# A change to a kernel

A Trainium2 kernel in raw Bass. Each change is traced through the code before it is run; then its result is given, and at the end why.

## The inputs

From the reference program:

~~~python
kernel_name = 'mk_gnn_preln_d2_gnn_r64_f3a61f'
~~~

The reference program's inputs, by name, type and shape:

~~~text
x: float32 [100000, 64]
src: int32 [50000]
dst: int32 [50000]
edge_attr_64: float32 [50000, 64]
edge_type_32: int32 [50000]
L0_gnn_W1: float32 [64, 128]
L0_gnn_b1: float32 [128]
L0_gnn_W2: float32 [128, 64]
L0_gnn_b2: float32 [64]
L1_gnn_relation_weight: float32 [32, 64, 64]
L1_gnn_res_w1: float32 [64, 64]
L1_gnn_res_w2: float32 [64, 64]
~~~

## The kernel

This version passes the check below. Parts that the changes do not touch are left out, as marked.

~~~python
from contextlib import ExitStack
import concourse.bass as bass
from concourse import mybir
ALU = mybir.AluOpType
ACT = mybir.ActivationFunctionType
AX = mybir.AxisListType
F32 = mybir.dt.float32
F16 = mybir.dt.float16
I32 = mybir.dt.int32
P = 128
N = 100000
E = 50000
D = 64
HID = 128
R = 32
EPS = 1e-5
CB = 32
BROWS = P * CB
NB = -(-N // BROWS)
NPAD = NB * BROWS
# ... lines 21 to 40 left out
QROWS = P * CQ
NQ = -(-N // QROWS)
G_QUADS = NQ // 2 - (NB - 1)
Q_TAIL_P = (N - (NQ - 1) * QROWS) // CQ
# ... lines 45 to 51 left out
def after(eng, sem, value):
    if isinstance(value, int) and value <= 0:
        return
    eng.wait_ge(sem, value)
def known(value, at_least, below):
    return not isinstance(value, int) or at_least <= value < below
# ... lines 58 to 68 left out
def build(nc, x, src, dst, eattr, etype, w1, b1, w2, b2, relw, rw1, rw2, out):
    with ExitStack() as ctx:
# ... lines 71 to 78 left out
        g0_t = nc.dram_tensor("g0_by_node", (NPAD, D), F32).ap()
        g1_t = nc.dram_tensor("g1_by_node", (NQ * QROWS, D), F32).ap()
# ... lines 81 to 126 left out
        stat = sb("stat", [P, 2, 6, CB])
# ... lines 128 to 157 left out
        arena = sb("arena", [P, KE * MW])
# ... lines 159 to 194 left out
        def quad_buffer(k):
            return part(arena, 8 * BW + k * MM, [MM])
# ... lines 197 to 211 left out
        waits_over = {e: sem("waits_over_" + e) for e in ("pool", "sp", "dve")}
# ... lines 213 to 216 left out
        A = sems("a", "rows centered square std g")
        a_in, a_g0 = sem2("a_x_loaded"), sem2("a_g0_stored")
        Q = sems("quad", "turned at h relu u g1 x1")
        q_g0, q_x, q_g1, q_x1 = (sem2("quad_" + k) for k in ("g0_loaded", "x_loaded", "g1_stored", "x1_stored"))
        B = sems("b", "rows centered square std h turned t o low leaky out")
        b_in, b_h, b_out = sem2("b_x1_loaded"), sem2("b_h_stored"), sem2("b_out_stored")
        e1 = sems("e1", "rows centered square std run head a turned at h relu u g1")
# ... lines 224 to 232 left out
        rel = sems("rel", "idx turned ht tr z th q att")
        rel_in, rel_got, rel_sent = ([sem(f"rel_{k}_{n}") for n in range(SB)] for k in ("loaded", "rows_here", "sent"))
        edges_in, soft, soft_pe, soft_exp = sem("edges_loaded"), sem("softmax_steps"), sem("softmax_rows"), sem("weights_ready")
        f = sems("f", "weighted run head rows two turned t o low leaky half out")
# ... lines 237 to 239 left out
        for s, steps, first in ((A, 6, 0), (B, 5, 0), (e1, 8, 0), (e2, 9, 4)):
# ... lines 241 to 243 left out
        ALL_QUADS = 16 * (NQ // 2)
        STORES = [16 * (NB // 2 + 1), 16 * (NB // 2)]
# ... lines 246 to 264 left out
                step(g, g % unroll, g // unroll)
        def over_slots(step, eng):
            for j in range(SB):
                step(j, j, j % 2, 0)
            with eng.Fori(1, NGS // SB) as i:
                for s in range(SB):
                    step(SB * i + s, s, s % 2, i)
            for j in range(NGS // SB * SB, NGS):
                step(j, j % SB, j % 2, j // SB)
        def over_perm(eng, step):
            whole = ETAIL // GT
            s0 = GE - 1 - whole
            assert s0 % 2 == 0
            step(0, 0, 0, "none")
            step(1, 1, 0, "none")
            with eng.Fori(1, s0 // 2) as i:
                step(2 * i, 0, i, "none")
                step(2 * i + 1, 1, i, "none")
            step(s0, 0, s0 // 2, "part")
            step(s0 + 1, 1, s0 // 2, "whole")
            with eng.Fori(s0 // 2 + 1, GE // 2) as i:
                step(2 * i, 0, i, "whole")
                step(2 * i + 1, 1, i, "whole")
        def features_in(u, kind):
            u0 = (GE - 1 - ETAIL // GT) // 2
            return 32 * (u + 1) if kind == "none" else 32 * u0 + 48 * (u + 1 - u0)
        def group(table, g):
            return table.rearrange("(p t) f -> p (t f)", p=P)[:, bass.ds(g * GW, GW)]
        def rows(table, b, parts=P, first=0):
            if isinstance(b, int):
                at = b * BROWS + first * CB
                return table[at:at + parts * CB, :].rearrange("(p c) f -> p (c f)", c=CB)
            return table[bass.ds(b * BROWS, BROWS), :].rearrange("(p c) f -> p (c f)", c=CB)
        def quad_rows(table, n):
            return table[bass.ds(n * QROWS, QROWS), :].rearrange("(p c) f -> p (c f)", c=CQ)
        def move_block(eng, dram, here, b, signal, store):
            parts = [(0, P)]
            if isinstance(b, int) and b == NB - 1 and dram.shape[0] == N:
                parts = [(0, TAIL_SPLIT), (TAIL_SPLIT, TAIL_P)]
            for lo, hi in parts:
                there, mine = rows(dram, b, hi - lo, lo), here[lo:hi, :]
                eng.dma_start(there if store else mine, mine if store else there).then_inc(signal, 16)
        def all_landed(eng, signals, counts):
            for q in range(2):
                eng.wait_ge(signals[q], counts[q] if isinstance(counts, list) else counts)
        @block.sync
        def _(sp):
            count = [0]
            def load(to, of):
                sp.dma_start(to, of).then_inc(loaded, 16)
                count[0] += 1
            def load_edges(tile, vec):
                full = vec[0:EFULL * KE].rearrange("(p t) -> p t", t=KE)
                load(tile[0:ESPLIT, 0:KE], full[0:ESPLIT, :])
                load(tile[ESPLIT:EFULL, 0:KE], full[ESPLIT:EFULL, :])
                load(tile[EFULL:P, 0:ETAIL], vec[EFULL * KE:E].unsqueeze(0))
            sp.wait_ge(filled, 1)
            load_edges(dsti, dst)
            load_edges(tmp_j, etype)
            load_edges(srci, src)
            ctx.enter_context(nc.allow_non_contiguous_dma(reason="one number in each partition"))
            later = dst[KE:EFULL * KE].rearrange("(p t) -> p t", t=KE)
            load(dsti[0:ESPLIT, KE:KE + 1], later[0:ESPLIT, 0:1])
            load(dsti[ESPLIT:EFULL - 1, KE:KE + 1], later[ESPLIT:EFULL - 1, 0:1])
            load(dsti[EFULL - 1:EFULL, KE:KE + 1], dst[EFULL * KE:EFULL * KE + 1].unsqueeze(0))
            load(w1_sb[0:D, :], w1)
            load(w1_sb[D:P, :], w1)
            load(w2_sb[:], w2)
            load(b1_sb[:], b1.unsqueeze(1))
            load(b2_sb[:], b2.partition_broadcast(P))
            load(res_in[0:D, 0:D], rw1)
            load(res_in[D:P, D:P], rw2)
            load(fix_two[0:D, 0:D], rw1)
            load(fix_two[D:P, D:P], rw1)
            assert count[0] == N_LOADS, count[0]
            pads = edge_t[E + 1:EPAD + 1, :].rearrange("(l s) w -> l (s w)", s=2)
            sp.dma_start(pads, zero[0:(EPAD - E) // 2, 0:2 * MW]).then_inc(zeroed, 16)
            rest = x1_t[NQ * QROWS:NPAD, :].rearrange("(p c) f -> p (c f)", p=P)
            sp.dma_start(rest, zero[:, 0:(NPAD - NQ * QROWS) // P * D]).then_inc(zeroed, 16)
            sp.wait_ge(zeroed, 16 * 2)
# ... lines 345 to 353 stand in the diff
                sp.dma_start(quad_rows(x1_t, n), quad_buffer(6 + q)).then_inc(q_x1[q], 16)
            def quad(n, q):
                if known(n, 2, NQ):
                    keep_quad(n - 2, q)
                if isinstance(n, int) and n == NQ - 1:
                    for lo, hi in ((0, Q_TAIL_P // 16 * 16), (Q_TAIL_P // 16 * 16, Q_TAIL_P)):
                        at = n * QROWS
                        sp.dma_start(quad_buffer(4 + q)[lo:hi, :], x[at + lo * CQ:at + hi * CQ, :].rearrange(
                            "(p c) f -> p (c f)", c=CQ)).then_inc(q_x[q], 16)
# ... lines 363 to 384 stand in the diff
                step_a(b, b % 2, b // 2)
            with sp.Fori(2, NB // 2 - 1) as i:
                step_a(2 * i, 0, i)
                step_a(2 * i + 1, 1, i)
            for b in range(NB - 3, NB):
                step_a(b, b % 2, b // 2)
            all_landed(sp, a_g0, STORES)
            all_landed(sp, x_kept, 16 * (GE // 2))
            def load_e1(g, q):
                after(sp, e1["centered"], g - 1)
# ... lines 395 to 408 stand in the diff
                    quad(n + 1, 1)
                if isinstance(g, int) and g == G_QUADS:
                    keep_quad(NQ - 2, 0)
                    keep_quad(NQ - 1, 1)
            load_e1(0, 0)
            sp.dma_start(fix_x[:], xd_t.rearrange("(p t) f -> p (t f)", p=P)[:, 0:D]).then_inc(fix_in, 16)
            over_both(sp, step_e1)
            all_landed(sp, q_x1, ALL_QUADS)
            all_landed(sp, e1_kept, 16 * (GE // 2))
            def load_a_rows(g, q):
                after(sp, e1["turned"], 2 * (g - 1))
                sp.dma_start(eslot(5 + q), group(a_t, g)).then_inc(e1_in[q], 16)
            def load_b(b, buffer):
                after(sp, B["out"], 4 * (b - 3))
                move_block(sp, x1_t, slot(B_X1[buffer]), b, b_in[buffer % 2], store=False)
            def keep_g1(g, q):
                sp.wait_ge(e1["g1"], 2 * (g + 1))
                sp.dma_start(group(g1d_t, g), eslot(7 + q)).then_inc(e1_kept[q], 16)
            def step_b(g, buffer, u):
                q = g % 2 if isinstance(g, int) else buffer % 2
                if known(g, 0, GE - 1):
                    load_a_rows(g + 1, 1 - q)
                if known(g, 0, NB - 1):
                    load_b(g + 1, (buffer + 1) % 4)
                if known(g, 1, GE):
                    keep_g1(g - 1, 1 - q)
                if known(g, 0, NB):
                    sp.wait_ge(B["h"], g + 1)
                    move_block(sp, h_t, slot(6 + q), g, b_h[q], store=True)
                if known(g, 1, NB + 1):
                    sp.wait_ge(B["out"], 4 * g)
                    move_block(sp, out, slot(9 - q), g - 1, b_out[1 - q], store=True)
            load_a_rows(0, 0)
            load_b(0, 0)
            over_both(sp, step_b, 4)
            keep_g1(GE - 1, 1)
            all_landed(sp, e1_kept, 32 * (GE // 2))
            sp.wait_ge(fix["ve"], FIX_1_STEPS)
            sp.dma_start(rel_sb[0:D, :, 0:D], relw.rearrange("r d e -> d r e")).then_inc(loaded, 16)
            sp.dma_start(rel_sb[D:P, :, D:P], relw.rearrange("r d e -> d r e")).then_inc(loaded, 16)
            sp.wait_ge(cleared, 4)
            lanes = slot_t.rearrange("(l s) w -> l (s w)", l=P)
            assert ZW * (GE - 2) == KS * RW
            def load_e2(g, q):
                after(sp, e2["h"], g - 1)
                sp.dma_start(eslot(q), group(xd_t, g)).then_inc(e2_in[q], 16)
                sp.dma_start(eslot(2 + q), group(g1d_t, g)).then_inc(e2_in[q], 16)
            def step_e2(g, q, u):
                if known(g, 1, GE - 1):
                    load_e2(g + 1, 1 - q)
                if known(g, 0, GE - 2):
                    sp.dma_start(lanes[:, bass.ds(g * ZW, ZW)], zero_slots).then_inc(zeroed, 16)
                sp.wait_ge(e2["h"], g + 1)
                sp.dma_start(group(x1d_t, g), eslot(4 + q)).then_inc(e2_kept[q], 16)
                sp.dma_start(group(hd_t, g), eslot(6 + q)).then_inc(e2_kept[q], 16)
            load_e2(0, 0)
            load_e2(1, 1)
            step_e2(0, 0, 0)
            step_e2(1, 1, 0)
            with sp.Fori(1, GE // 2 - 1) as i:
                step_e2(2 * i, 0, i)
                step_e2(2 * i + 1, 1, i)
            step_e2(GE - 2, 0, GE // 2 - 1)
            step_e2(GE - 1, 1, GE // 2 - 1)
            all_landed(sp, e2_kept, 32 * (GE // 2))
            sp.wait_ge(zeroed, 16 * (2 + GE - 2))
            sp.wait_ge(fix["sent"], 48)
            by_edge = eattr[0:EFULL * KE, :].rearrange("(p t) f -> p t f", t=KE)
            def load_perm(s, q, u, kind):
                g = GE - 1 - s
                after(sp, c["tmp"], s - 1)
                sp.sem_inc(waits_over["sp"], 1)
                sp.dma_start(eslot(q), group(hd_t, g)).then_inc(c_hd[q], 16)
                after(sp, c_sent[q], 16 * GT * u)
                for lo, hi in ((0, ESPLIT), (ESPLIT, EFULL)):
                    sp.dma_start(perm_rows[lo:hi, q, :, 0:D], by_edge[lo:hi, bass.ds(g * GT, GT), :]).then_inc(c_ef[q], 16)
                if kind == "whole":
                    sp.dma_start(perm_rows[EFULL:P, q, :, 0:D],
                                 eattr[bass.ds(g * GT + EFULL * KE, GT), :].unsqueeze(0)).then_inc(c_ef[q], 16)
                if kind == "part":
# ... lines 489 to 491 left out
            all_landed(sp, c_sent, ALL)
# ... lines 493 to 499 left out
            all_landed(sp, b_out, [STORES[0] + 16, STORES[1]])
# ... lines 501 to 511 left out
        def _(dve):
# ... lines 513 to 614 left out
            def quad(n, q, u):
                dve.wait_ge(Q["g1"], n + 1)
                dve.wait_ge(q_x[q], 16 * (u + 1) + (16 if isinstance(n, int) and n == NQ - 1 else 0))
                after(dve, q_x1[q], 16 * u)
                link(tt(quad_buffer(6 + q), quad_buffer(2 + q), quad_buffer(4 + q), ALU.add), Q["x1"], 2 * n + 1)
                tt(cols(quad_buffer(6 + q)), cols(quad_buffer(6 + q)), b2_over(CQ), ALU.add).then_inc(Q["x1"], 1)
            def step_a(b, q, u):
                st = stat[:, q]
                dve.wait_ge(a_in[q], 16 * (u + 1) + (16 if isinstance(b, int) and b == NB - 1 else 0))
                centre(A, b, st, CB, slot(q), slot(2 + q))
                if known(b, 2, NB):
                    quad(2 * b - 4, 0, b - 2)
                deviation(A, b, st, slot(4 + q))
                link(tt(st[:, 5, :], st[:, 4, :], dinv[:, bass.ds(b * CB, CB)], ALU.mult), A["rows"], row_steps(A, b, 6))
                after(dve, a_g0[q], 16 * u)
                relu_times(slot(6 + q), slot(2 + q), st[:, 5, :], CB).then_inc(A["g"], 1)
                count_edges(b, R - NB + b)
                if known(b, 2, NB):
                    quad(2 * b - 3, 1, b - 2)
# ... lines 634 to 654 left out
            def step_e1(g, q, u):
# ... lines 656 to 658 left out
                if known(g, 0, G_QUADS + 1):
                    quad(n - 2, 0, NB - 2 + g)
# ... lines 661 to 671 left out
                if known(g, 0, G_QUADS + 1):
                    quad(n - 1, 1, NB - 2 + g)
# ... lines 674 to 691 left out
            def step_b(g, buffer, u4):
                q, u = buffer % 2, 2 * u4 + buffer // 2
                x1, x1_before = slot(B_X1[buffer]), slot(B_X1[(buffer - 1) % 4])
                st = stat[:, q]
# ... lines 696 to 809 left out
            def step_perm(s, q, u, kind):
# ... lines 811 to 813 left out
                dve.sem_inc(waits_over["dve"], 1)
                link(tt(cols(eslot(2)), cols(eslot(q)), wide(ends[:, bass.ds(g * GT, GT)], GT), ALU.mult), c["tmp"], s + 1)
                after(dve, c_sent[q], 16 * GT * u)
                for j in range(GT):
# ... lines 818 to 820 left out
                    else:
                        later = h_last[:] if isinstance(s, int) and s == 0 else perm_rows[:, 1 - q, 0, D + 2:RW]
# ... lines 823 to 888 left out
            def step_f(g, q, u):
                if known(g, 0, GE):
# ... lines 891 to 897 left out
                    after(dve, f["turned"], 4 * g)
# ... lines 899 to 921 left out
        def _(pool):
# ... lines 923 to 929 left out
            def alone():
                pool.sem_inc(waits_over["pool"], 1)
# ... lines 932 to 955 left out
            all_landed(pool, a_g0, STORES)
# ... lines 957 to 969 left out
                scatter(table, fix_i[:, 0:1], row[:], N - 1, fix["sent"])
            over_groups(pool, lambda g, q, u: get(e1, e1_src, e1_got, g0_t, g, q, u))
            all_landed(pool, q_g1, ALL_QUADS)
            def send_g1(g, q, u):
                pool.wait_ge(e1["g1"], 2 * (g + 1))
                send(g1_t, 0, e1_sent, g, q, eslot(7 + q))
            over_groups(pool, send_g1)
            send_fix(0, g1_t, fix_g1)
            all_landed(pool, e1_sent, ALL)
            pool.wait_ge(fix["sent"], 16)
            def send_e2(g, q, u):
                pool.wait_ge(e2["h"], g + 1)
                send(h_t, 1, e2_sent, g, q, eslot(6 + q))
            get(e2, e2_src, e2_got, g1_t, 0, 0, 0)
            get(e2, e2_src, e2_got, g1_t, 1, 1, 0)
            all_landed(pool, b_h, STORES)
            send_e2(0, 0, 0)
            with pool.Fori(1, GE // 2) as i:
                get(e2, e2_src, e2_got, g1_t, 2 * i, 0, i)
                send_e2(2 * i - 1, 1, i - 1)
                get(e2, e2_src, e2_got, g1_t, 2 * i + 1, 1, i)
                send_e2(2 * i, 0, i)
            send_e2(GE - 1, 1, GE // 2 - 1)
            send_fix(1, h_t, fix_h)
            all_landed(pool, e2_kept, 32 * (GE // 2))
            scatter(hd_t, hd_i[:, 0:1], fix_h[:], EPAD - 1, fix["sent"])
            all_landed(pool, e2_sent, ALL)
            pool.wait_ge(fix["sent"], 48)
            gather(h_last[:], h_t, last_i[:, 0:1], fix["sent"])
            def send_perm(s, q, u, kind):
                pool.wait_ge(c_ef[q], features_in(u, kind))
                pool.wait_ge(c_meta, s + 1)
                pool.wait_ge(out_idx_ready, 2 * GE + s + 1)
                pool.wait_ge(c["hf"], GT * (s + 1))
                alone()
                for k in range(GT):
                    scatter(slot_t, out_idx[:, q, k:k + 1], perm_rows[:, q, k, :], P * KS - 1, c_sent[q])
            over_perm(pool, send_perm)
            def rel_get(j, s, u):
                pool.wait_ge(rel_in[s], 16 * (u + 1))
                alone()
                for k in range(GS):
                    gather(slot_w[:, s, k, RW:RW + D], h_t, slot_w[:, s, k, D:D + 1].bitcast(I32), rel_got[s])
            def rel_send(j, s):
                pool.wait_ge(rel["idx"], 2 * j + 2)
                pool.wait_ge(rel["att"], j + 1)
                alone()
                for k in range(GS):
                    scatter(edge_t, slot_idx[:, s, k:k + 1], slot_w[:, s, k, RW:WW], EPAD, rel_sent[s])
            def step_rel(j, s, q, u):
                rel_get(j, s, u)
                if known(j, 2, NGS):
                    rel_send(j - 2, (s - 2) % SB)
            over_slots(step_rel, pool)
            for j in range(NGS - 2, NGS):
                rel_send(j, j % SB)
            all_landed(pool, b_out, [STORES[0] + 16, STORES[1]])
            def send_f(g, q, u):
                pool.wait_ge(f["out"], 4 * (g + 1))
                send(out, 3, f_sent, g, q, eslot(7 + q))
            over_groups(pool, send_f)
            send_fix(2, out, fix_out)
            all_landed(pool, f_sent, ALL)
            pool.wait_ge(fix["sent"], 80)
        @block.scalar
        def _(act):
            copy, activation = nc.scalar.copy, nc.scalar.activation
            act.wait_ge(deg_read, 1)
            activation(degs[:, 1, :], degs[:, 0, :], ACT.Sqrt).then_inc(deg_root, 1)
            def square(s, n, xc, sq):
                act.wait_ge(s["centered"], n + 1)
                buffers = 2 if s is A else 1
                after(act, s["rows"], row_steps(s, n - buffers, 3))
                activation(sq, xc, ACT.Square).then_inc(s["square"], 1)
            def root(s, n, st):
                act.wait_ge(s["rows"], row_steps(s, n, 4))
                activation(st[:, 3, :], st[:, 2, :], ACT.Sqrt).then_inc(s["std"], 1)
            act.wait_ge(prep, at_step["edge degrees"])
            activation(tmp_b[:, 0:KE], tmp_a[:, 0:KE], ACT.Sqrt).then_inc(prep_act, 1)
            act.wait_ge(prep, at_step["fix degrees"])
# ... lines 1050 to 1059 stand in the diff
                activation(part(chain, 2 * MM + q * 2 * MM, [2 * MM]), bank(2 + q * 2, 2), ACT.Relu,
                           bias=b1_sb[:, 0:1]).then_inc(Q["relu"], 1)
            def quad_u(n, q, u):
                act.wait_ge(Q["u"], n + 1)
                after(act, q_g1[q], 16 * u)
                after(act, Q["x1"], 2 * (n - 1))
                copy(quad_buffer(2 + q), bank(6 + q)).then_inc(Q["g1"], 1)
            def quad(n, q, u, before=None, after_it=None):
                if known(n, 0, NQ - 1):
                    quad_turned(n + 1, 1 - q)
                if before:
                    before()
                quad_hidden(n, q)
                if known(n, 1, NQ):
                    quad_u(n - 1, 1 - q, u - (1 - q))
                if after_it:
                    after_it()
# ... lines 1077 to 1084 stand in the diff
                    root(A, b, stat[:, q])
            for b in range(4):
                step_a(b, b % 2, b // 2)
            with act.Fori(2, NB // 2) as i:
# ... lines 1089 to 1094 stand in the diff
                n, half = 2 * (NB - 1) + 2 * g, NB - 1 + g
                if known(g, 0, GE - 1):
                    after(act, e1_got[1 - q], 16 * GT * (u + q))
                    index(src_idx, meta[:, :, 0], g + 1, 1 - q, e1_src)
                if known(g, 0, G_QUADS):
                    quad(n, 0, half, after_it=lambda: square(e1, g, eslot(2), eslot(3)))
                    quad(n + 1, 1, half, after_it=lambda: root(e1, g, estat[:]))
                else:
                    if g == G_QUADS:
                        quad_u(NQ - 1, 1, NQ // 2 - 1)
# ... lines 1105 to 1110 stand in the diff
                after(act, e1["h"], n - 1)
                copy(part(chain, c * MM, [MM])[:, 0:w], bank(0)[:, 0:w]).then_inc(e1["at"], 1)
            def e1_relu(g, c):
                n, w = 2 * g + c, (4 - c) * P
                act.wait_ge(e1["h"], n + 1)
                after(act, e1["u"], n - 1)
                activation(part(chain, 2 * MM + c * 2 * MM, [2, MM])[:, :, 0:w], banks[:, 2:4, 0:w], ACT.Relu,
                           bias=b1_sb[:, 0:1]).then_inc(e1["relu"], 1)
            def b_turn(b, z):
                n = 4 * b + z
                act.wait_ge(B["turned"], n + 1)
                after(act, B["o"], n - 1)
                copy(part(arena, 10 * BW + z % 2 * MM, [MM]), bank((1, 7)[z % 2])).then_inc(B["t"], 1)
            def b_low(b, z):
                n = 4 * b + z
                act.wait_ge(B["o"], n + 1)
                after(act, B["leaky"], n - 1)
                nc.scalar.mul(part(arena, 10 * BW + (2 + z % 2) * MM, [MM]), bank(4 + z % 2), 0.01).then_inc(B["low"], 1)
            def index_g1(g, q, u):
                after(act, e1_sent[q], 16 * GT * u)
                index(out_idx, outi, g, q, out_idx_ready)
            def step_b(g, q, u):
                two, three = known(g, 1, NB + 1), known(g, 0, NB)
                for name, c in (("b_turn", 0), ("e_turn", 0), ("b_turn", 1), ("b_low", 0), ("e_relu", 0), ("b_turn", 2),
                                ("b_low", 1), ("square", 0), ("e_turn", 1), ("b_turn", 3), ("b_low", 2), ("root", 0),
                                ("e_relu", 1), ("b_low", 3)):
                    if name == "e_turn":
                        e1_turn(g, c)
                    if name == "e_relu":
                        e1_relu(g, c)
                    if name == "b_turn" and two:
                        b_turn(g - 1, c)
                    if name == "b_low" and two:
                        b_low(g - 1, c)
                    if name == "square" and three:
                        square(B, g, slot(2), slot(3))
                    if name == "root" and three:
                        root(B, g, stat[:, q])
                if known(g, 1, GE):
                    index_g1(g - 1, 1 - q, u - (1 - q))
            over_both(act, step_b)
            index_g1(GE - 1, 1, GE // 2 - 1)
            act.wait_ge(fix["ve"], at_step["variance 0"])
            activation(fix_s[:, 10:11], fix_s[:, 9:10], ACT.Sqrt).then_inc(fix["act"], 1)
            act.wait_ge(fix["pe"], 2)
            copy(fix_t[0:D, :], bank(1)[0:D, 0:P]).then_inc(fix["act"], 1)
            act.wait_ge(fix["pe"], 3)
            activation(fix_hid[:], bank(2)[:, 0:P], ACT.Relu, bias=b1_sb[:, 0:1]).then_inc(fix["act"], 1)
            all_landed(act, e1_sent, ALL)
            def step_e2(g, q, u):
                if known(g, 0, GE - 1):
                    after(act, e2_got[1 - q], 16 * GT * (u + q))
                    index(src_idx, meta[:, :, 0], g + 1, 1 - q, e2_src)
                after(act, e2_sent[q], 16 * GT * u)
                index(out_idx, outi, g, q, out_idx_ready)
                square(e2, g, eslot(2 + q), eslot(8))
                root(e2, g, estat[:])
            index(src_idx, meta[:, :, 0], 0, 0, e2_src)
            step_e2(0, 0, 0)
            step_e2(1, 1, 0)
            with act.Fori(1, GE // 2 - 1) as i:
                step_e2(2 * i, 0, i)
                step_e2(2 * i + 1, 1, i)
            step_e2(GE - 2, 0, GE // 2 - 1)
            step_e2(GE - 1, 1, GE // 2 - 1)
            act.wait_ge(fix["ve"], at_step["variance 1"])
            activation(fix_s[:, 10:11], fix_s[:, 9:10], ACT.Sqrt).then_inc(fix["act"], 1)
            all_landed(act, e2_sent, ALL)
            act.wait_ge(sort, at_step["slot rows"])
            def step_perm(s, q, u, kind):
                g = GE - 1 - s
                after(act, c_sent[q], 16 * GT * u)
                copy(perm_rows.bitcast(I32)[:, q, :, D:D + 2], meta[:, bass.ds(g * GT, GT), :]).then_inc(c_meta, 1)
                index(out_idx, slot_row, g, q, out_idx_ready)
            over_perm(act, step_perm)
            def rel_turn(j, q):
                act.wait_ge(rel["turned"], j + 1)
                after(act, rel["tr"], j - 1)
                copy(slot_ht[:, q], bank(q).rearrange("p (k s) -> p k s", s=P)).then_inc(rel["ht"], 1)
            def rel_tanh(j, q):
# ... lines 1191 to 1202 left out
            all_landed(act, c_sent, ALL)
# ... lines 1204 to 1210 left out
            def f_turned(g, c):
                n, w = 4 * g + c, min(4, GT - 4 * c) * P
                act.wait_ge(f["turned"], n + 1)
# ... lines 1214 to 1245 left out
        def _(pe):
# ... lines 1247 to 1249 left out
            def count(t, k):
                pe.wait_ge(hot_made, 2 * (t + 1))
                first, last = isinstance(t, int) and t == 0, isinstance(t, int) and t == KE - 1
# ... lines 1253 to 1278 left out
            def quad_turn(n, q, u):
                pe.wait_ge(q_g0[q], 16 * (u + 1))
                after(pe, Q["at"], n - 1)
                for k in range(CQ // 2):
                    ins = transpose(bank(q)[:, k * P:(k + 1) * P], quad_buffer(q)[:, k * P:(k + 1) * P], ident[:])
                ins.then_inc(Q["turned"], 1)
            def quad_output(n, q):
                pe.wait_ge(Q["relu"], n + 1)
                after(pe, Q["g1"], n - 1)
                output(6 + q, part(chain, 2 * MM + q * 2 * MM, [2 * MM]), CQ).then_inc(Q["u"], 1)
            def quad(n, q, u):
                if known(n, 0, NQ - 1):
                    quad_turn(n + 1, 1 - q, u + q)
                pe.wait_ge(Q["at"], n + 1)
                after(pe, Q["relu"], n - 1)
                hidden(2 + q * 2, part(chain, q * MM, [MM]), MM).then_inc(Q["h"], 1)
                if known(n, 1, NQ):
                    quad_output(n - 1, 1 - q)
            quad_turn(0, 0, 0)
            for n in range(4):
                quad(n, n % 2, n // 2)
            with pe.Fori(2, NQ // 2 - 1) as i:
                quad(2 * i, 0, i)
                quad(2 * i + 1, 1, i)
            quad(NQ - 2, 0, NQ // 2 - 1)
            quad(NQ - 1, 1, NQ // 2 - 1)
            quad_output(NQ - 1, 1)
            pe.wait_ge(Q["g1"], NQ)
            def e1_turn(g, q, u, c):
# ... lines 1308 to 1313 left out
                ins.then_inc(e1["turned"], 1)
# ... lines 1315 to 1324 left out
            def b_turn(b, q, z):
# ... lines 1326 to 1331 left out
                ins.then_inc(B["turned"], 1)
# ... lines 1333 to 1372 left out
            def rel_turn(j, s, q, u):
# ... lines 1374 to 1377 left out
                ins.then_inc(rel["turned"], 1)
# ... lines 1379 to 1400 left out
            def f_turn(g, c):
# ... lines 1402 to 1407 left out
                ins.then_inc(f["turned"], 1)
# ... lines 1409 to 1445 left out
~~~

## The check

Each version is built for the chip and then run in the instruction-level simulator with its race detector on. The run must end, and the outputs must be finite and agree with the reference within bounds. A version can fail by a data race, a semaphore race, a deadlock, NaN or inf, wrong values, a read of memory that it has not written, or a refusal by the build. The simulator fills memory that was never written with NaN and refuses most reads of bytes that still belong to an earlier tile. The race detector takes semaphore waits and drains, with what follows from them, as order. Queue order serves between TensorE's matmuls and transposes, except in the row-tile case below; on another engine it does not order a compute instruction's write after an earlier compute instruction's read, whatever the distance. It also counts as data races, when nothing orders them, two engines on one PSUM bank and 32-partition quadrant, reads included; two matmuls from different row tiles of one tiling mode into one bank and quadrant; and two Pool instructions in which different Q7 cores both read or both write the same 16 partitions, the cores being counted from each operand's start partition. A wait on an engine's compute instruction covers its earlier compute instructions. Most reads of SBUF or PSUM bytes last written under another tensor's name are refused, padding included.

## Change 1, to the kernel above

~~~diff
--- before.py
+++ after.py
@@ -345,9 +345,6 @@
             def load_a(b, q):
                 after(sp, A["centered"], b - 1)
                 move_block(sp, x, slot(q), b, a_in[q], store=False)
-            def load_g0(n, q):
-                after(sp, Q["turned"], n - 1)
-                sp.dma_start(quad_buffer(q), quad_rows(g0_t, n)).then_inc(q_g0[q], 16)
             def keep_quad(n, q):
                 sp.wait_ge(Q["x1"], 2 * (n + 1))
                 sp.dma_start(quad_rows(g1_t, n), quad_buffer(2 + q)).then_inc(q_g1[q], 16)
@@ -363,22 +360,12 @@
                 else:
                     sp.dma_start(quad_buffer(4 + q), quad_rows(x, n)).then_inc(q_x[q], 16)
             def step_a(b, q, u):
-                if known(b, 1, NB):
-                    if isinstance(b, int) and b == 1:
-                        sp.wait_ge(a_g0[0], 16)
-                        load_g0(0, 0)
-                        load_g0(1, 1)
-                    else:
-                        sp.wait_ge(a_g0[1 - q], 16 * (u + q))
-                        sp.sem_inc(waits_over["sp"], 1)
-                    load_g0(2 * b, 0)
                 if known(b, 0, NB - 1):
                     load_a(b + 1, 1 - q)
                 sp.wait_ge(A["g"], b + 1)
                 move_block(sp, g0_t, slot(6 + q), b, a_g0[q], store=True)
                 if known(b, 1, NB):
                     quad(2 * b - 2, 0)
-                    load_g0(2 * b + 1, 1)
                     quad(2 * b - 1, 1)
             load_a(0, 0)
             for b in range(4):
@@ -395,14 +382,10 @@
                 sp.dma_start(eslot(q), group(xd_t, g)).then_inc(e1_in[q], 16)
             def step_e1(g, q, u):
                 n = 2 * (NB - 1) + 2 * g
-                if known(g, 0, G_QUADS - 1):
-                    load_g0(n + 2, 0)
                 if known(g, 0, GE - 1):
                     load_e1(g + 1, 1 - q)
                 if known(g, 0, G_QUADS):
                     quad(n, 0)
-                if known(g, 0, G_QUADS - 1):
-                    load_g0(n + 3, 1)
                 sp.wait_ge(e1["a"], g + 1)
                 sp.dma_start(group(a_t, g), eslot(5 + q)).then_inc(e1_kept[q], 16)
                 if known(g, 0, G_QUADS):
@@ -1050,10 +1033,14 @@
             activation(fix_s[:, 6:7], fix_s[:, 5:6], ACT.Sqrt).then_inc(prep_act, 1)
             def index(ring, of, g, q, signal):
                 copy(ring[:, q, :], of[:, bass.ds(g * GT, GT)]).then_inc(signal, 1)
+            def load_g0(n, q):
+                act.dma_start(quad_buffer(q), quad_rows(g0_t, n)).then_inc(q_g0[q], 16)
             def quad_turned(n, q):
                 act.wait_ge(Q["turned"], n + 1)
                 after(act, Q["h"], n - 1)
                 copy(part(chain, q * MM, [MM]), bank(q)).then_inc(Q["at"], 1)
+                if known(n, 0, NQ - 2):
+                    load_g0(n + 2, q)
             def quad_hidden(n, q):
                 act.wait_ge(Q["h"], n + 1)
                 after(act, Q["u"], n - 1)
@@ -1077,8 +1064,16 @@
             def step_a(b, q, u):
                 square(A, b, slot(2 + q), slot(4 + q))
                 if isinstance(b, int) and b == 1:
+                    act.wait_ge(a_g0[0], 16)
+                    load_g0(0, 0)
+                    load_g0(1, 1)
                     quad_turned(0, 0)
-                if known(b, 1, NB):
+                    root(A, 1, stat[:, 1])
+                    quad(0, 0, 0)
+                    act.wait_ge(a_g0[1], 16)
+                    quad(1, 1, 0)
+                elif known(b, 2, NB):
+                    act.wait_ge(a_g0[1 - q], 16 * (u + q))
                     quad(2 * b - 2, 0, b - 1, before=lambda: root(A, b, stat[:, q]))
                     quad(2 * b - 1, 1, b - 1)
                 else:
@@ -1089,6 +1084,7 @@
                 step_a(2 * i, 0, i)
                 step_a(2 * i + 1, 1, i)
             step_a(NB - 1, 0, NB // 2)
+            all_landed(act, a_g0, STORES)
             all_landed(act, x_kept, 16 * (GE // 2))
             index(src_idx, meta[:, :, 0], 0, 0, e1_src)
             def step_e1(g, q, u):
@@ -1105,6 +1101,7 @@
                     square(e1, g, eslot(2), eslot(3))
                     root(e1, g, estat[:])
             over_both(act, step_e1)
+            all_landed(act, q_g0, [ALL_QUADS + 16, ALL_QUADS])
             def e1_turn(g, c):
                 n, w = 2 * g + c, (4 - c) * P
                 act.wait_ge(e1["turned"], n + 1)
~~~

### Trace

**Step 1. The hunks in order.**
- SP: `load_g0` is deleted, with its wait on `Q["turned"]`, its DMA into `quad_buffer(q)` and its increment of `q_g0[q]`.
- SP `step_a`: the waits on `a_g0`, the `waits_over["sp"]` increment and the loads go.
- SP `step_e1`: both loads go.
- ACT: a new `load_g0`. `quad_turned(n, q)` issues `load_g0(n + 2, q)` after its copy, where `known(n, 0, NQ - 2)`.
- ACT `step_a`: step 1 is written out, and later steps wait on `a_g0[1 - q]`.
- ACT after phase A: `all_landed(act, a_g0, STORES)`.
- ACT after e1: `all_landed(act, q_g0, [ALL_QUADS + 16, ALL_QUADS])`.

**Step 2. Sizes.** NB = ceil(100000/4096) = 25 and NPAD = 102400. The turn puts CQ//2 transposes of 128 columns into one 512-column bank, and the hidden layer fills two banks, so CQ = 8, QROWS = 1024 and NQ = 98. Then G_QUADS = 49 - 24 = 25 and ALL_QUADS = 784. One block holds four quads.

**Step 3. Is quad_buffer(q) free when the new load writes it?** The reader is PE `quad_turn`, which ends in `ins.then_inc(Q["turned"], 1)`. ACT runs `act.wait_ge(Q["turned"], n + 1)` before the copy and the load, so the transposes of quad n have finished. The matmuls finish in order, so the last one's increment covers them all. Free.

**Step 4. Are the g0 rows stored before the load reads them?**
- Step 1: `act.wait_ge(a_g0[0], 16)` covers block 0. Loads 0, 1, then 2 (in `quad_turned(0)`) and 3 (in `quad_turned(1)`) read rows 0 to 4095, which is block 0. Then `act.wait_ge(a_g0[1], 16)` covers block 1, and `quad(1)` turns quad 2 and loads quad 4, rows 4096 to 5119, block 1.
- Step 2 (q=0, u=1) waits `a_g0[1]` >= 16. Loads 5 and 6 are in block 1.
- Step 3 (q=1, u=1) waits `a_g0[0]` >= 32, block 2. Loads 7 and 8 are in blocks 1 and 2.
- Step b loads at most quad 2b+2, in block (b+1)//2, which is at most b-1 for b >= 3. Step 24 loads quad 50, block 12.
- In e1 `STORES` has been awaited, [208, 192]: 13 even and 12 odd blocks, one DMA each, since g0_t has NPAD rows and is not split.

Each load reads landed bytes.

**Step 5. Can the ACT waits close a cycle in phase A?** In step b ACT waits for the store of block b-1 before `root(A, b)`. That store needs `A["g"]` >= b, so DVE step b-1. DVE there needs the root of b-1, done in the previous ACT step, and `Q["g1"]` for quads 2b-6 and 2b-5. ACT step b-1 issues `quad_u` for 2b-5 and 2b-4, and step b-2 for 2b-7 and 2b-6, so both are done. SP must have left step b-2, whose `keep_quad(2b-7)` needs `Q["x1"]` from DVE step b-2. All are earlier.

In step 1, `root(A, 1, ...)` stands before `act.wait_ge(a_g0[1], 16)`, so block 1 can finish and be stored while ACT waits. Without that order it would hang.

For `all_landed(act, a_g0, STORES)`, block 24 needs root 24 (done) and `Q["g1"]` for 44 and 45, done in steps 23 and 24. No cycle.

**Step 6. Can PE and ACT starve each other?** PE `quad(n)` starts with `quad_turn(n+1)`, which waits for load n+1 and for `Q["at"]` >= n. Load n+1 is issued after the copy of quad n-1, and that copy needs only turn n-1 and hidden n-2. First trips: loads 0 and 1, turn 0, copy 0, load 2, turn 1, copy 1, load 3, hidden 0, turn 2 (`q_g0[0]` >= 32, met by load 2). The order advances.

**Step 7. Semaphore counts on q_g0.** Load n+2 is issued only after turn n, and turn n waited for load n in full. One load is in flight per semaphore, so no partial increments mix. PE waits 16, 32, ... up to 784 on each.

**Step 8. Why `ALL_QUADS + 16` on q_g0[0]?** The guard `known(n, 0, NQ - 2)` stops loads only for integer n. Quad 96 is turned inside `quad(95)`, at g = 23. With an integer g the load of quad 98 is suppressed and `q_g0[0]` ends at 784, so the wait for 800 would hang. With g = 23 in the loop the load is issued and 800 is exact.

The body of `over_both` is left out. The printed uses bound it: SP `step_b` with `known(g, 0, NB - 1)` and `quad(97)` with `known(n, 0, NQ - 1)` need g = 24 to be an integer. Pairs and fours from a loop ending at 24 both fit, and 24 is the natural end. The count then agrees with 50 even loads and 49 odd ones. This remains the one open line.

**Step 9. The extra load itself.** It reads rows 100352 to 101375, within NPAD, and block 24's store wrote every row of 98304 to 102399. It writes `quad_buffer(0)` after turn 96, and nobody reads that data. The next printed use of this area is phase B: eight quad buffers of MM from 8*BW occupy slots 8 and 9, the `out` slots. DVE's `out` for block 0 depends on ACT's `B["t"]` and `B["low"]`, which ACT raises after the new `all_landed` on q_g0. The list `B_X1` is left out; the printed roles occupy 2, 3, 6, 7, 8, 9 and 10. Ordered as far as printed.

**Step 10. Removed waits on SP.** Did SP need `Q["turned"]` or `a_g0` elsewhere? The x load into `quad_buffer(4 + q)` follows `keep_quad(n - 2)`, which waits `Q["x1"]`. The first ones follow `sp.wait_ge(A["g"], b + 1)` with b = 1. The g1 and x1 stores wait `Q["x1"]`. `waits_over["sp"]` has no printed waiter. Nothing is lost.

**Step 11. Legality and ACT neighbours.** The Trainium skill's DMA page allows HWDGE copies from ACT, and a DMA's waits happen on the issuing sequencer before dispatch. The load writes SBUF from DRAM with contiguous rows. The copy before it touches the chain and bank(q), not the quad buffer. The longest added run of waits before one instruction in a loop is `a_g0`, `turned`, `h`: three, as in `quad_u`. `root` still runs once per block in the three branches b = 0, b = 1 and b >= 2.

**Step 12. Weighing.** No race, hang or stale read follows from printed lines. The remaining risk is the count of 800, which hangs if the loop ends before g = 23, and ACT register pressure in the build. The riskiest access is the surplus load of quad 98 into `quad_buffer(0)`, closed by `all_landed(act, q_g0, [ALL_QUADS + 16, ALL_QUADS])`. The forecast is that the version should pass.

Verdict before the run: it passes the check (chance of passing: 80 in 100).

### Result

The version passed the check.

## Why change 1 passed

A near version failed with a data race:

~~~text
RaceCondition: Single-core race (core 0)
WRITE(arena) without proper synchronization with prior op WRITE(arena) that updates quad_g0_loaded_even to 800, but this WRITE only waited on quad_g0_loaded_even >= 784. The prior op is SDMA packets on HWDGE queue of Activation (qActDynamicHW) engines 0,1,2,3,4,5,6,7,8,9,10,11,12,13,14,15 (#98 on engine 0).
[cut]
~~~

From that version to this one:

~~~diff
--- before.py
+++ after.py
@@ -1102,4 +1102,5 @@
                     root(e1, g, estat[:])
             over_both(act, step_e1)
+            all_landed(act, q_g0, [ALL_QUADS + 16, ALL_QUADS])
             def e1_turn(g, c):
                 n, w = 2 * g + c, (4 - c) * P
~~~

The riskiest access is the surplus load. `if known(n, 0, NQ - 2):` drops a load only for an integer `n`. Inside the e1 loop `n` is an expression, so at g = 23 `quad(n + 1, 1, ...)` copies out the turned quad 96 and issues `load_g0(98, 0)`. That is the 50th load on `q_g0[0]`, which therefore ends at 16 * 50 = 800, although PE's last wait there, for quad 96, is 784. No consumer ever waits for the load of quad 98, and it writes `quad_buffer(0)` in the arena, which phase B reuses.

`all_landed(act, q_g0, [ALL_QUADS + 16, ALL_QUADS])` supplies the wait: 800 and 784. It stands before ACT's phase B work, so whatever depends on that work follows the load.

The near version lacks only this line. Its message names exactly the gap: a prior WRITE(arena) on the Activation queue that takes `quad_g0_loaded_even` to 800, against a later WRITE(arena) that had waited only for 784. The message does not name the later writer; likely it is DVE's output of block 0 into slot 8. The rule comes from the message and from the DMA page: only the full completion count shows that a DMA has landed. A late landing that overwrites the newer data on a chip was not run.

The trace in hindsight. The forecast was right. Steps 8 and 9 decided it: the unsuppressed load of quad 98, the count of 800, and the wait that orders it before phase B. The message confirms 800 and so settles the doubt of steps 8 and 12 about where the loop ends.

Step 6 is false in "that copy needs only turn n-1 and hidden n-2": for quad n-1, `after(act, Q["h"], n - 1)` becomes a wait for n-2, which hidden n-3 meets. No wait cycle follows from the correction.

Step 5 asks for more than the stores need. DVE runs `quad(2 * b - 3, 1, b - 2)` after the increment of `A["g"]`, so the store of block 24 needs `Q["g1"]` for quad 44 but not for 45, and the store of block b-1 needs it for 2b-6 but not for 2b-5. Its conclusion stands.

Step 9 rested on left-out lines: `B_X1`, the sizes behind `8 * BW + k * MM`, and DVE's phase B. Step 8 rested on the left-out body of `over_both`.

To carry over. When prefetches move to another engine under a guard that acts only on integer indices, count the DMAs actually issued in the last loop trip, and check that someone waits for that full count before the buffer's memory is reused.
